# PSUM bank layout for round sums, transposes and messages in the GNN kernel, with a fifth pick bank and split table and output stores

A Trainium2 kernel in raw Bass, reviewed for correctness before it was run.

## The reference

~~~python
import numpy as np
import jax
import jax.numpy as jnp
def _softmax(x, axis=-1):
    return jax.nn.softmax(x, axis=axis)
def _gelu(x):
    return jax.nn.gelu(x, approximate=True)
def _silu(x):
    return jax.nn.silu(x)
def _sigmoid(x):
    return jax.nn.sigmoid(x)
def _layernorm(x, axis=-1, eps=1e-05):
    m = jnp.mean(x, axis=axis, keepdims=True)
    v = jnp.var(x, axis=axis, keepdims=True)
    return (x - m) / jnp.sqrt(v + eps)
def _scatter_add(tgt, idx, src, axis=0):
    return tgt.at[idx].add(src)
def _segment_sum(src, seg, n):
    return jax.ops.segment_sum(src, seg, n)
kernel_name = 'mk_gnn_preln_d1_gnn_r8_5a7bb6'
def setup_inputs(seed: int=0):
    np.random.seed(seed)
    _w = jnp.asarray
    def _rec_inputs():
        import jax
        import jax.numpy as jnp
        _gk = jax.random.key(seed)
        x = 0.0001712 + 1 * jax.random.normal(jax.random.fold_in(_gk, 1), (12500, 16), jnp.float32)
        src = jax.random.randint(jax.random.fold_in(_gk, 2), (400000,), 0, 12500, jnp.int32)
        dst = jax.random.randint(jax.random.fold_in(_gk, 3), (400000,), 0, 12500, jnp.int32)
        _o = jnp.argsort(dst, stable=True)
        src = src[_o]
        dst = dst[_o]
        edge_attr_8 = 0.000714719 + 1.00021 * jax.random.normal(jax.random.fold_in(_gk, 11), (400000, 8), jnp.float32)
        return (x, src, dst, edge_attr_8)
    x, src, dst, edge_attr_8 = _rec_inputs()
    def _L0_gnn_setup():
        import jax, jax.numpy as jnp
        import numpy as np
        N_NODES = 6250
        N_EDGES = 50000
        D = 16
        E_FEAT = 8
        N_LAYERS = 3
        BN_EPS = 1e-05
        def _nnconv(x, src, dst, edge_attr, ew, eb, rw, rb):
            W = (edge_attr @ ew + eb).reshape(edge_attr.shape[0], x.shape[1], rw.shape[1])
            xj = x[src]
            msg = jnp.einsum('ei,eio->eo', xj, W)
            agg = jax.ops.segment_sum(msg, dst, num_segments=x.shape[0])
            return agg + x @ rw + rb
        def _batchnorm(x, gamma, beta):
            mean = jnp.mean(x, axis=0)
            var = jnp.mean(jnp.square(x - mean), axis=0)
            return (x - mean) * jax.lax.rsqrt(var + BN_EPS) * gamma + beta
        key = jax.random.key(seed)
        ks = jax.random.split(key, 12)
        x = jax.random.normal(ks[0], (N_NODES, D), dtype=jnp.float32)
        edge_index = jax.random.randint(ks[1], (2, N_EDGES), 0, N_NODES, dtype=jnp.int64)
        edge_attr = jax.random.normal(ks[2], (N_EDGES, E_FEAT), dtype=jnp.float32)
        s = 0.1
        edge_w = jax.random.normal(ks[3], (N_LAYERS, E_FEAT, D * D), dtype=jnp.float32) * s
        edge_b = jax.random.normal(ks[4], (N_LAYERS, D * D), dtype=jnp.float32) * s
        root_w = jax.random.normal(ks[5], (N_LAYERS, D, D), dtype=jnp.float32) * s
        root_b = jax.random.normal(ks[6], (N_LAYERS, D), dtype=jnp.float32) * s
        bn_gamma = jnp.ones((N_LAYERS - 1, D), dtype=jnp.float32)
        bn_beta = jnp.zeros((N_LAYERS - 1, D), dtype=jnp.float32)
        pred_w = jax.random.normal(ks[7], (D, D), dtype=jnp.float32) * s
        pred_b = jax.random.normal(ks[8], (D,), dtype=jnp.float32) * s
        return {'x': x, 'edge_index': edge_index, 'edge_attr': edge_attr, 'edge_w': edge_w, 'edge_b': edge_b, 'root_w': root_w, 'root_b': root_b, 'bn_gamma': bn_gamma, 'bn_beta': bn_beta, 'pred_w': pred_w, 'pred_b': pred_b}
    _L0_gnn_all = _L0_gnn_setup()
    _L0_gnn_in = {k: v for k, v in _L0_gnn_all.items() if k in ('edge_w', 'edge_b', 'root_w', 'root_b', 'bn_gamma', 'bn_beta', 'pred_w', 'pred_b')}
    del _L0_gnn_all
    return {'x': x, 'src': src, 'dst': dst, 'edge_attr_8': edge_attr_8, 'L0_gnn_edge_w': _L0_gnn_in['edge_w'], 'L0_gnn_edge_b': _L0_gnn_in['edge_b'], 'L0_gnn_root_w': _L0_gnn_in['root_w'], 'L0_gnn_root_b': _L0_gnn_in['root_b'], 'L0_gnn_bn_gamma': _L0_gnn_in['bn_gamma'], 'L0_gnn_bn_beta': _L0_gnn_in['bn_beta'], 'L0_gnn_pred_w': _L0_gnn_in['pred_w'], 'L0_gnn_pred_b': _L0_gnn_in['pred_b']}
def reference(x, src, dst, edge_attr_8, L0_gnn_edge_w, L0_gnn_edge_b, L0_gnn_root_w, L0_gnn_root_b, L0_gnn_bn_gamma, L0_gnn_bn_beta, L0_gnn_pred_w, L0_gnn_pred_b):
    import jax
    import jax.numpy as jnp
    def _L0_gnn_ref(x, edge_index, edge_attr, edge_w, edge_b, root_w, root_b, bn_gamma, bn_beta, pred_w, pred_b):
        import jax, jax.numpy as jnp
        import numpy as np
        N_NODES = 6250
        N_EDGES = 50000
        D = 16
        E_FEAT = 8
        N_LAYERS = 3
        BN_EPS = 1e-05
        def _nnconv(x, src, dst, edge_attr, ew, eb, rw, rb):
            W = (edge_attr @ ew + eb).reshape(edge_attr.shape[0], x.shape[1], rw.shape[1])
            xj = x[src]
            msg = jnp.einsum('ei,eio->eo', xj, W)
            agg = jax.ops.segment_sum(msg, dst, num_segments=x.shape[0])
            return agg + x @ rw + rb
        def _batchnorm(x, gamma, beta):
            mean = jnp.mean(x, axis=0)
            var = jnp.mean(jnp.square(x - mean), axis=0)
            return (x - mean) * jax.lax.rsqrt(var + BN_EPS) * gamma + beta
        src, dst = (edge_index[0], edge_index[1])
        h = x
        for i in range(N_LAYERS - 1):
            h = _nnconv(h, src, dst, edge_attr, edge_w[i], edge_b[i], root_w[i], root_b[i])
            h = _batchnorm(h, bn_gamma[i], bn_beta[i])
            h = jax.nn.relu(h)
        h = _nnconv(h, src, dst, edge_attr, edge_w[-1], edge_b[-1], root_w[-1], root_b[-1])
        h = jax.nn.relu(h)
        return h @ pred_w + pred_b
    edge_index = jnp.stack([src, dst])
    h = jnp.maximum(_layernorm(x, axis=-1), 0.0)
    x = x + _L0_gnn_ref(h, edge_index, edge_attr_8, L0_gnn_edge_w, L0_gnn_edge_b, L0_gnn_root_w, L0_gnn_root_b, L0_gnn_bn_gamma, L0_gnn_bn_beta, L0_gnn_pred_w, L0_gnn_pred_b)
    return x
_drawn_inputs = setup_inputs
def setup_inputs(seed=0):
    import zlib
    import numpy as np
    out = dict(_drawn_inputs(seed))
    spreads = {'L0_gnn_bn_gamma': (1.0, 0.2), 'L0_gnn_bn_beta': (0.0, 0.1)}
    factors = {'L0_gnn_root_b': 7.314}
    for name, (base, spread) in spreads.items():
        noise = np.random.default_rng([zlib.crc32(name.encode()), seed]).standard_normal(out[name].shape)
        drawn = base * np.exp(spread * noise) if base else spread * noise
        out[name] = jnp.asarray(drawn.astype(out[name].dtype))
    for name, factor in factors.items():
        out[name] = (out[name] * factor).astype(out[name].dtype)
    return out
~~~

## The kernel before

This version passed the check below.

Parts that the change does not touch are left out, as marked.

~~~python
from contextlib import ExitStack
import concourse.bass as bass
from concourse import mybir
P = 128
ALU = mybir.AluOpType
ACT = mybir.ActivationFunctionType
AX_X = mybir.AxisListType.X
F32 = mybir.dt.float32
F32R = mybir.dt.float32r
I16 = mybir.dt.int16
I32 = mybir.dt.int32
U8 = mybir.dt.uint8
TILES = 25
RUN = 5
BLOCKS = TILES // RUN
PICKS = (10, 10, 11, 10)
MOST = max(PICKS)
FOLD = 4
FINE = 28
ROWS = 448
PASSES = 2 * FOLD - 1
BANKS = 4
SLOTS = 5
PAIR = 2
GANG = 4
SPAN = 100
SHIFTS = 4
QUAD = 4
MERGE_AT = 3
SEND_AT = 8
HALF = MOST - 5
KEYS = 3
TURNS = 3
BREATH = 7
TRIPLE = 3
WIN = 32
FAR_WIN = 112
NODE_P = 125
ROOM = 4
SUB = 4
EPS = 1e-5
PARTS_OF_ROWS = (0, 15, 21, 25)
ROOT_AT = 17
NORM_AT = 20
SPREAD_P = 120
CREDIT = SLOTS
def gnn_kernel(nc, x, src, dst, edge_attr, edge_w, edge_b, root_w, root_b, gamma, beta, pred_w, pred_b, out):
    N, D = x.shape
    E, F = edge_attr.shape
    L = edge_w.shape[0]
    FD = F * D
    GE = P * TILES
    G = E // GE
    BODIES = G // SLOTS
    PER = N // NODE_P
    CHUNKS = PER // SUB
    CN = NODE_P * SUB
    NB = G * BLOCKS
    R = -(-NB // GANG)
    QROUNDS = QUAD * BLOCKS // GANG
    FAR = -(-N // FAR_WIN)
# ... lines 62 to 64 left out
    SELW = FINE * D
    HALF_P = P // 2
    PLACES = FINE * ROWS
    assert SELW <= 512 and PLACES >= N and 2 * ROWS == PASSES * P
    table = nc.dram_tensor("node_table", [PLACES, D], F32, kind="Internal").ap()
    keys = nc.dram_tensor("edge_keys", [G, MOST * P], I16, kind="Internal").ap()
# ... lines 71 to 85 left out
    with ExitStack() as ctx:
        def sb(name, shape, dt=F32):
            return ctx.enter_context(nc.sbuf_tensor(name, shape, dt))
        def ps(name, shape):
            return ctx.enter_context(nc.psum_tensor(name, shape, F32))
        def sem(name):
            return ctx.enter_context(nc.semaphore(name))
        idx = [sb(f"idx{u}", [P, TILES - min(PICKS)], I32) for u in range(SLOTS)]
        ea = [sb(f"ea{u}", [P, TILES, F]) for u in range(SLOTS)]
        WIDTH = D + FD
# ... lines 96 to 117 left out
        NODES = FOLD * SELW
# ... lines 119 to 126 left out
        KEYED = MOST * P
        USED = max(PER * D, NODES)
# ... lines 129 to 133 left out
        SOURCES = (BLOCKS - BLOCKS // 2) * RUN * P
# ... lines 135 to 163 left out
        LAST_OF_FIRST = L * G - 1 - (L * G - 1) % TRIPLE
        assert CHUNKS * NODE_P <= TILES * WIDTH and LAST_OF_FIRST < L * G - 1
        ENDS = [0, 7, 13, 19, CHUNKS]
# ... lines 167 to 193 left out
            distance[i][:].rearrange("p a b -> p (a b)").bitcast(dt)[:, 0:n]
            for i, dt, n in ((0, I32, RUN), (1, F32, RUN * F), (2, F32, RUN)))
        far_ea = far_ea.rearrange("p (j f) -> p j f", f=F)
        far_hot = spread[:].rearrange("p a b c -> p (a b c)")[:, 0:RUN * FAR_WIN].rearrange("p (j w) -> p j w", w=FAR_WIN)
        far_z = z[0][0:FAR_WIN, :]
        far_zT = zT[:].rearrange("p q w -> p (q w)")[:, 0:FAR_WIN]
        far_zxT = zxT[:].rearrange("p q w -> p (q w)")[:, 0:FAR_WIN]
        far_col = sb("far_col", [P, 1])
        far_col_i = sb("far_col_i", [P, 1], I32)
        bank = [ps(f"bank{i}", [P, 512]) for i in range(8)]
        QUADS = -(-G // QUAD)
        p_z = [bank[i][:, 0:D + FD] for i in range(PAIR)]
        p_zT = [bank[2][:, i * 2 * SPAN:i * 2 * SPAN + SPAN] for i in range(PAIR)]
        p_zxT = [bank[2][0:D, i * 2 * SPAN + SPAN:(i + 1) * 2 * SPAN] for i in range(PAIR)]
        assert PAIR * 2 * SPAN <= 512
        p_agg = [bank[2][q % GANG * WIN:q % GANG * WIN + D, q // GANG * SPAN:(q // GANG + 1) * SPAN]
                 for q in range(QROUNDS)]
        p_far, p_far_agg = bank[0][0:FAR_WIN, 0:D + FD], bank[1][0:D, 0:FAR_WIN]
        p_farT, p_farxT = bank[2][:, 0:FAR_WIN], bank[2][0:D, FAR_WIN:2 * FAR_WIN]
        p_sel = [bank[3 + i][:, 0:SELW] for i in range(BANKS)]
        p_t = [bank[i][0:NODE_P, 0:SUB * D].rearrange("p (m d) -> p m d", d=D) for i in range(TURNS)]
        WIDE = TILES * F
        assert PAIR * WIDE + FAR_WIN <= 512
        p_ea = [bank[7][:, i * WIDE:(i + 1) * WIDE].rearrange("p (j f) -> p j f", f=F) for i in range(PAIR)]
        p_col = bank[7][:, PAIR * WIDE:PAIR * WIDE + FAR_WIN]
        p_pred = [bank[i][0:NODE_P, :].rearrange("p (m d) -> p m d", d=D) for i in range(len(ENDS) - 1)]
        p_norm = bank[6][0:NODE_P, 0:2 * D]
        p_r = [bank[i][0:D, 0:CN].rearrange("d (m p) -> d m p", m=SUB) for i in range(TURNS, 2 * TURNS)]
        p_root = [bank[TURNS + i // GANG][i % GANG * WIN:i % GANG * WIN + D, 0:CN].rearrange("d (m p) -> d m p", m=SUB)
                  for i in range(2 * GANG)]
        s_const = sem("const_loaded")
        s_dst = sem("dst_loaded")
# ... lines 226 to 286 left out
        s_res = sem("results_ready")
        s_out = sem("output_written")
        s_mark = sem("wait_passed")
        s_fgo = sem("far_group_begun")
        s_fload = sem("far_edges_loaded")
        s_fgath = sem("far_gathered")
        s_fprod = sem("far_products_ready")
        s_fv = sem("far_vector_step")
        s_fhot = sem("far_onehot_ready")
        s_fseg = sem("far_segments_summed")
        s_fz = sem("far_sums_copied")
        s_fT = sem("far_sums_transposed")
        s_fzT = sem("far_transposed_copied")
        s_fmm = sem("far_messages_ready")
        s_fadd = sem("far_messages_added")
        block = ctx.enter_context(nc.Block())
        def table_written(layer):
            return 2 * 16 + layer * (len(PARTS_OF_ROWS) - 1) * 16
        def chunk_of(c):
            return agg[:, 0:N].rearrange("d (p m) -> d m p", m=PER)[:, bass.ds(c * SUB, SUB), :]
        def run_of(c):
            return agg[:, c * CN:(c + 1) * CN].rearrange("d (m p) -> d m p", m=SUB)
        def bodies(eng):
            for b in range(BODIES):
                yield b, b == 0, b == BODIES - 1
        def node_chunks(eng, n0):
            for c in range(CHUNKS):
                yield c, c % SLOTS, n0 + c
        def rounds_done(g):
            return R if g == G - 1 else BLOCKS * (g + 1) // GANG
        def rounds_of(g):
            return range(rounds_done(g - 1) if g else 0, rounds_done(g))
        def stepped(k):
            return k // G * R + rounds_done(k % G)
        def summed(k):
            return k // G * R + -(-(k % G + 1) * BLOCKS // GANG)
        def quad_rounds(q):
            return range(q * QROUNDS, min((q + 1) * QROUNDS, R))
        def landed(eng, layer, g):
            done = sum(fetches(i) for i in range(g % SLOTS, g + 1, SLOTS))
            every = sum(fetches(i) for i in range(g % SLOTS, G, SLOTS))
            eng.wait_ge(s_gath[g % SLOTS], (layer * every + done) * 16)
        def strips(k, of_act):
            return [i for i in range(GANG) if (i == GANG - 1 or (i == GANG - 2 and k % 2 == 1)) == of_act]
        def strips_until(k, of_act):
            return sum(len(strips(i, of_act)) for i in range(k + 1))
        def strip(k, i):
            here = slice(ENDS[k], ENDS[k + 1])
            return (last_h[i * WIN:i * WIN + D, here, :],
                    agg[:, 0:N].rearrange("d (p c i) -> d i c p", i=SUB, c=CHUNKS)[:, i, here, :])
        def ends_quad(g):
            return g % QUAD == QUAD - 1 or g == G - 1
        def apart(eng):
            eng.sem_inc(s_mark, 1)
        def farthest(eng):
            eng.wait_ge(s_flag, 1)
            return eng.value_load(far_i[0:1, 0:1], min_val=0, max_val=N + WIN)
        @block.sync
        def _(sp):
            for some in slice(0, SPREAD_P), slice(SPREAD_P, NODE_P):
                sp.dma_start(x_nm[some, :, :], x.rearrange("(p m) d -> p m d", m=PER)[some, :, :]).then_inc(s_x, 16)
            sp.dma_start(w_all[:], edge_w.rearrange("l f (i o) -> (f i) l o", o=D)).then_inc(s_const, 16)
            sp.dma_start(eb_all[:], edge_b.rearrange("l (i o) -> i l o", o=D)).then_inc(s_const, 16)
# ... lines 350 to 353 left out
            sp.dma_start(pw[:], pred_w).then_inc(s_const, 16)
            sp.dma_start(pb[:], pred_b[None, :].to_broadcast([NODE_P, D])).then_inc(s_const, 16)
            def write_table(layer):
                by_node = table[0:N, :].rearrange("(p m) d -> p m d", m=PER)
                if layer == 0:
                    sp.wait_ge(s_rows, 1)
                    for some in slice(0, SPREAD_P), slice(SPREAD_P, NODE_P):
                        sp.dma_start(by_node[some, :, :], rows[some, :, :]).then_inc(s_table, 16)
                else:
                    for k in range(len(PARTS_OF_ROWS) - 1):
                        sp.wait_ge(s_rows, 1 + (layer - 1) * (len(PARTS_OF_ROWS) - 1) + k + 1)
                        here = slice(PARTS_OF_ROWS[k] * SUB, PARTS_OF_ROWS[k + 1] * SUB)
                        sp.dma_start(by_node[:, here, :], rows[:, here, :]).then_inc(s_table, 16)
                sp.wait_ge(s_table, table_written(layer))
                sp.wait_ge(s_padw, 16)
                by_row = table.rearrange("(r f) d -> r (f d)", f=FINE)
                whole = (FOLD - 1) * P
                sp.dma_start(nodes_raw[:, 0:FOLD - 1, :, :].rearrange("p k f d -> p k (f d)"),
                             by_row[0:whole, :].rearrange("(k p) x -> p k x", p=P)).then_inc(s_nload, 16)
                for i in range(2):
                    sp.dma_start(nodes_raw[i * HALF_P:(i + 1) * HALF_P, FOLD - 1, :, :].rearrange("p f d -> p (f d)"),
                                 by_row[whole:ROWS, :]).then_inc(s_nload, 16)
            def load_far(layer):
                with sp.Fori(0, NB) as n:
                    sp.wait_ge(s_fgo, layer * NB + n + 1)
# ... lines 379 to 389 left out
            def load_keys(layer, b, u):
                sp.wait_ge(s_keyd, 16)
                sp.wait_ge(s_low, (layer * G + b * SLOTS) * 2 + (2 * u + 2 * CREDIT - 2))
                g = b * SLOTS + u
                sp.dma_start(key[u % KEYS][:, first_pick(g):MOST, :].rearrange("p t e -> p (t e)"),
                             keys[g:g + 1, first_pick(g) * P:MOST * P].to_broadcast([P, picks(g) * P])).then_inc(s_key[u], 16)
            AHEAD = 2
            def load_others(layer):
# ... lines 398 to 403 left out
                if layer == L - 1:
                    sp.wait_ge(s_node, (layer * 2 + 1) * CHUNKS + CREDIT)
                    sp.dma_start(last_x, x.rearrange("(p m) d -> p m d", m=PER)).then_inc(s_last_x, 16)
                far = farthest(sp)
                with sp.If(far > WIN - 1):
# ... lines 409 to 418 left out
                load_keys(0, 0, u)
            for layer in range(L - 1):
                load_others(layer)
                for u in range(SLOTS):
                    load_edges(layer + 1, 0, u)
                for u in range(AHEAD):
                    load_keys(layer + 1, 0, u)
                write_table(layer + 1)
            load_others(L - 1)
            for k in range(len(ENDS) - 1):
                sp.wait_ge(s_res, k + 1)
                here = slice(ENDS[k] * SUB, ENDS[k + 1] * SUB)
                sp.dma_start(out.rearrange("(p m) d -> p m d", m=PER)[:, here, :], rows[:, here, :]).then_inc(s_out, 16)
            sp.wait_ge(s_out, (len(ENDS) - 1) * 16)
        @block.gpsimd
        def _(pool):
            pool.iota(col_i, [[1, P]], base=0, channel_multiplier=0).then_inc(s_iota, 1)
            pool.iota(row_i[:], [[0, 1]], base=0, channel_multiplier=1).then_inc(s_iota, 1)
            for k in range(FOLD):
                pool.iota(low_id_i[:, k:k + 1], [[0, 1]], base=k * P, channel_multiplier=1).then_inc(s_iota, 1)
            def gather_far(layer):
                with pool.Fori(0, NB) as n:
                    pool.wait_ge(s_fload, (layer * NB + n) * 32 + 32)
                    apart(pool)
                    for j in range(RUN):
                        pool.indirect_dma_start(
# ... lines 445 to 447 left out
            def gather(layer):
                pool.wait_ge(s_table, table_written(layer))
                apart(pool)
                for b in range(BODIES):
# ... lines 452 to 474 left out
        def _(dve):
# ... lines 476 to 508 left out
            step(nc.vector.tensor_tensor(squares, rows, rows, ALU.mult))
            nc.vector.tensor_reduce(ln_v[:], squares, AX_X, ALU.add).then_inc(s_var, 1)
            dve.wait_ge(s_std, 1)
            step(nc.vector.reciprocal(ln_r[:], ln_v[:]))
            ln_rb = ln_r[:].unsqueeze(2).to_broadcast([NODE_P, PER, D])
            step(nc.vector.tensor_tensor(rows, rows, ln_rb, ALU.mult))
            nc.vector.tensor_scalar(rows, rows, 0.0, None, ALU.max).then_inc(s_rows, 1)
            dve.wait_ge(s_src, 16)
            spans = [(slice(MOST - 2 * RUN, MOST), by_tile[:, SOURCES // (RUN * P) - 2:, :, :].rearrange("g a j p -> g a j p"), RUN)]
# ... lines 518 to 529 left out
            step(nc.vector.tensor_scalar(fine_f, fine_f, float(FINE), None, ALU.is_ge))
            nc.vector.tensor_tensor(key16, fine_f, place.bitcast(I32), ALU.add).then_inc(s_key16, 1)
            dve.wait_ge(s_key16, 1)
            step(nc.vector.tensor_scalar(place, key16, float(FINE), None, ALU.mult))
# ... lines 534 to 536 left out
            for c in range(-(-MOST // GANG)):
                some = min(GANG, MOST - c * GANG)
                dve.wait_ge(s_fineT, c + 1)
                nc.vector.tensor_copy(fine[:, :, c * GANG:c * GANG + some].rearrange("p g t -> p t g"),
                                      bank[c][:, 0:some * G].rearrange("p (t g) -> p t g", g=G)).then_inc(s_fine, 1)
            dve.wait_ge(s_dst, 32)
            step(nc.vector.tensor_copy(dst_at, dst_at.bitcast(I32)))
# ... lines 544 to 581 left out
            def root_sums(layer):
                for c, u, n in node_chunks(dve, layer * 2 * CHUNKS):
                    dve.wait_ge(s_root, n + (1 + CREDIT))
                    nc.vector.tensor_scalar(run_of(c), p_root[c % len(p_root)], rb_all[:, bass.ds(layer, 1)], None,
                                            ALU.add).then_inc(s_node, 1)
                dve.wait_ge(s_node, (layer * 2 + 1) * CHUNKS + CREDIT)
                apart(dve)
            def segments_far(layer):
                with dve.Fori(0, NB) as n:
# ... lines 591 to 593 left out
                    nc.vector.tensor_scalar(far_rel, dst_rel[:, bass.ds(n, 1), :].rearrange("p n j -> p (n j)"),
                                            float(FAR_WIN - WIN), None, ALU.add).then_inc(s_fv, 1)
                    nc.vector.tensor_scalar(far_col[:], base_f[:, bass.ds(n, 1)], float(WIN - FAR_WIN), None,
                                            ALU.add).then_inc(s_fv, 1)
                    dve.wait_ge(s_fload, m0 * 32 + 32)
                    dve.wait_ge(s_fgath, m0 * (16 * RUN) + 16 * RUN)
                    products(x_far, x_far[:, :, 0:D], far_ea).then_inc(s_fprod, 1)
                    with dve.Fori(0, FAR) as w:
                        m = m0 * FAR + w
                        dve.wait_ge(s_fv, done + w * 3 + 2)
                        nc.vector.tensor_scalar(far_rel, far_rel, -float(FAR_WIN), None, ALU.add).then_inc(s_fv, 1)
                        nc.vector.tensor_scalar(far_col[:], far_col[:], float(FAR_WIN), float(N), ALU.add,
                                                ALU.min).then_inc(s_fv, 1)
# ... lines 607 to 613 left out
                        dve.wait_ge(s_fmm, m + 1)
                        nc.vector.tensor_tensor(here, here, p_far_agg, ALU.add).then_inc(s_fadd, 1)
                        dve.wait_ge(s_fadd, m + 1)
                        apart(dve)
# ... lines 618 to 659 left out
            def take_picks(layer, b, u, half):
# ... lines 661 to 666 left out
                for t in range(t0, t1):
                    n = before + t - first_pick(k % G)
                    dve.wait_ge(s_pick, n + 1)
                    nc.vector.tensor_tensor(
                        spread[:, t - t0, :, :],
                        mask[k % PAIR][:, t, :].unsqueeze(1).to_broadcast([P, D, FINE]),
                        p_sel[n % BANKS].rearrange("p (d f) -> p d f", d=D), ALU.mult).then_inc(s_taken, 1)
                dve.wait_ge(s_taken, n + 1)
                nc.vector.tensor_reduce(xg[u % SLOTS][:, TILES - MOST + t0:TILES - MOST + t1, :],
                                        spread[:, 0:t1 - t0, :, :], AX_X, ALU.add).then_inc(s_xg, 1)
            def multiply_picked(layer, b, u):
                k = layer * G + b * SLOTS + u
# ... lines 679 to 684 left out
            def multiply_fetched(layer, b, u):
                k = layer * G + b * SLOTS + u
                landed(dve, layer, b * SLOTS + u)
                here = slice(0, fetches(k % G))
                products(xw[k % TRIPLE][:, here, :], xg[u][:, here, :],
                         p_ea[k % PAIR][:, here, :]).then_inc(s_prod, 1)
            def set_merges(layer, g):
                for r in rounds_of(g):
                    n = layer * R + r
                    if n >= SHIFTS:
                        dve.wait_ge(s_T, n - SHIFTS + 1)
                    nc.vector.tensor_scalar(merge[r % SHIFTS][:], p_col[:, 0:SPAN], slide[:, r:r + 1], None,
                                            ALU.is_equal).then_inc(s_merge, 1)
            def read_bases(rounds):
                return [dve.value_load(base_i[0:1, r:r + 1], min_val=0, max_val=N - 1) for r in rounds]
            def add_quad(layer, q, bases):
                rounds = quad_rounds(q)
                dve.wait_ge(s_mm, layer * QUADS + q + 1)
                for r, base in zip(rounds, bases):
                    here = agg[:, bass.ds(base, SPAN)]
                    dve.wait_ge(s_add, layer * R + r + CREDIT)
                    nc.vector.tensor_tensor(here, here, p_agg[r % QROUNDS], ALU.add).then_inc(s_add, 1)
            def copy_features(layer, b, u):
                body = layer * BODIES + b + u // SLOTS
                k = layer * G + b * SLOTS + u
                u = u % SLOTS
                dve.wait_ge(s_idx[u], body * 32 + 32)
                dve.wait_ge(s_prod, k + CREDIT - 1)
                nc.vector.tensor_copy(p_ea[k % PAIR], ea[u][:]).then_inc(s_ea, 1)
            def segments(layer):
                copy_features(layer, 0, 0)
                set_masks(layer, 0, 0)
                set_masks(layer, 0, 1)
                take_picks(layer, 0, 0, 0)
                take_picks(layer, 0, 0, 1)
                for b, first, last in bodies(dve):
                    for u in range(SLOTS):
                        another = not (last and u == SLOTS - 1)
                        g = b * SLOTS + u
                        ended = quad_rounds((g - 1) // QUAD) if g and ends_quad(g - 1) else range(0)
                        under_picked = (len(ended) + 1) // 2
                        multiply_picked(layer, b, u)
# ... lines 727 to 740 left out
                if layer == L - 1:
                    dve.wait_ge(s_last_x, 16)
                    nc.vector.tensor_tensor(last_x, last_x, pb[:].unsqueeze(1).to_broadcast([NODE_P, PER, D]),
                                            ALU.add).then_inc(s_shift, 1)
                add_quad(layer, QUADS - 1, read_bases(quad_rounds(QUADS - 1)))
                dve.wait_ge(s_add, layer * R + (R + CREDIT))
                apart(dve)
                far = farthest(dve)
# ... lines 749 to 761 left out
            BN_STEPS = 4 + 2 * (len(PARTS_OF_ROWS) - 1)
            for layer in range(L - 1):
# ... lines 764 to 788 left out
                for k in range(len(PARTS_OF_ROWS) - 1):
                    dve.wait_ge(s_node, (layer * 2 + 1) * CHUNKS + PARTS_OF_ROWS[k + 1] + CREDIT)
                    here = rows[:, PARTS_OF_ROWS[k] * SUB:PARTS_OF_ROWS[k + 1] * SUB, :]
                    link(nc.vector.tensor_tensor(here, here, scale.to_broadcast(here.shape), ALU.mult))
                    link(nc.vector.tensor_tensor(here, here, shift.to_broadcast(here.shape), ALU.add))
                    nc.vector.tensor_scalar(here, here, 0.0, None, ALU.max).then_inc(s_rows, 1)
                assert taken[0] == BN_STEPS
                compare_targets(layer + 1, 0, 0)
# ... lines 797 to 800 left out
            def finish(k):
                here = slice(ENDS[k] * SUB, ENDS[k + 1] * SUB)
                dve.wait_ge(s_pred, k + 1)
                nc.vector.tensor_tensor(rows[:, here, :], p_pred[k][:, 0:here.stop - here.start, :], last_x[:, here, :],
                                        ALU.add).then_inc(s_res, 1)
            dve.wait_ge(s_shift, 1)
            dve.wait_ge(s_clear, 1)
# ... lines 808 to 815 left out
        def _(act):
            act.dma_start(src_rows, src.rearrange("(g e) -> g e", g=G)[:, GE - SOURCES:GE]).then_inc(s_src, 16)
            act.wait_ge(s_var, 1)
            nc.scalar.activation(ln_v[:], ln_v[:], ACT.Sqrt, bias=eps[0:NODE_P, :], scale=1.0 / D).then_inc(s_std, 1)
            act.dma_start(dst_at.bitcast(I32)[:, NB // 2:NB, :],
                          dst_b[NB // 2:NB, :, :].rearrange("n p j -> p n j")).then_inc(s_dst, 16)
            act.wait_ge(s_rows, 1)
            for cb in range(CHUNKS // SLOTS):
# ... lines 824 to 826 left out
                for u in range(SLOTS):
                    c = cb * SLOTS + u
                    nc.scalar.activation(stage[u], rows[:, bass.ds(c * SUB, SUB), :], ACT.Copy).then_inc(s_stage, 1)
                for u in range(SLOTS):
                    c = cb * SLOTS + u
                    act.wait_ge(s_chT, cb * SLOTS + (u + 1))
                    nc.scalar.activation(chunk_of(c), p_r[u % TURNS], ACT.Copy).then_inc(s_first, 1)
            act.wait_ge(s_first, CHUNKS)
            def normed(number, **norm):
                for c, u, n in node_chunks(act, number * CHUNKS):
                    act.wait_ge(s_root, n + 1)
                    nc.scalar.activation(hT[u][:], run_of(c), ACT.Relu, **norm).then_inc(s_hT, 1)
            normed(0)
            def copy_rounds(layer, g):
                for r in rounds_of(g):
                    n = layer * R + r
                    act.wait_ge(s_round, n + 1)
                    if n >= PAIR:
                        act.wait_ge(s_T, n - PAIR + 1)
                    nc.scalar.activation(z[r % PAIR][:], p_z[r % PAIR], ACT.Copy).then_inc(s_z, 1)
            def copy_transposed(layer, rounds):
                if rounds:
                    act.wait_ge(s_T, layer * R + rounds[-1] + 1)
                for r in rounds:
                    n = layer * R + r
                    if r % QROUNDS == 0 and n:
                        act.wait_ge(s_mm, layer * QUADS + r // QROUNDS)
                    nc.scalar.activation(zT[:, r % QROUNDS, :], p_zT[n % PAIR], ACT.Copy)
                    nc.scalar.activation(zxT[:, r % QROUNDS, :], p_zxT[n % PAIR], ACT.Copy).then_inc(s_zT, 1)
            def copy_segments_far(layer):
                with act.Fori(0, NB) as n:
                    with act.Fori(0, FAR) as w:
                        m = (layer * NB + n) * FAR + w
                        act.wait_ge(s_fseg, m + 1)
                        nc.scalar.activation(far_z, p_far, ACT.Copy).then_inc(s_fz, 1)
                        act.wait_ge(s_fT, m + 1)
                        nc.scalar.activation(far_zT, p_farT, ACT.Copy)
                        nc.scalar.activation(far_zxT, p_farxT, ACT.Copy).then_inc(s_fzT, 1)
            def compare_keys(layer, b, u, half, between=None):
                body = layer * BODIES + b + u // SLOTS
                k = layer * G + b * SLOTS + u
# ... lines 868 to 885 left out
            def copy_picked_rows(layer, b, u):
# ... lines 887 to 890 left out
                taken = slice(fetches(k % G), TILES)
                nc.scalar.activation(xw[k % TRIPLE][:, taken, 0:D], xg[u][:, taken, :], ACT.Copy).then_inc(s_xc, 1)
            def copy_fetched_rows(layer, b, u):
                k = layer * G + b * SLOTS + u
                landed(act, layer, b * SLOTS + u)
                here = slice(0, fetches(k % G))
                nc.scalar.activation(xw[k % TRIPLE][:, here, 0:D], xg[u][:, here, :], ACT.Copy).then_inc(s_xc, 1)
            def copy_segments(layer):
                for u, half in ((0, 0), (0, 1), (1, 0), (1, 1)):
# ... lines 900 to 917 left out
            for layer in range(L - 1):
                copy_segments(layer)
                for c, u, n in node_chunks(act, (layer * 2 + 1) * CHUNKS):
                    if c == ROOT_AT:
                        act.wait_ge(s_var, layer + 2)
                        nc.scalar.activation(bn_d[:], bn_m[:, 1:2], ACT.Sqrt, bias=eps[0:D, :]).then_inc(s_std, 1)
                    act.wait_ge(s_root, n + (1 + CREDIT))
                    nc.scalar.activation(rows[:, bass.ds(c * SUB, SUB), :], p_t[u % TURNS], ACT.Copy).then_inc(s_node, 1)
                act.wait_ge(s_bn, layer + 1)
                normed(layer * 2 + 2, bias=bn_b[:], scale=bn_a[:])
# ... lines 928 to 935 left out
        def _(pe):
# ... lines 937 to 944 left out
            def find_bases():
# ... lines 946 to 953 left out
                nc.tensor.matmul(bank[2][:, P:P + G], ones[0:G, :], low_d[:, GANG * G:NB], start=True,
                                 stop=True).then_inc(s_baseT, 1)
                pe.wait_ge(s_base, 3)
                nc.tensor.transpose(bank[0][0:1, 0:P], far_p[:], ident[:]).then_inc(s_baseT, 1)
            for cb in range(CHUNKS // SLOTS):
                if cb == CHUNKS // SLOTS - 2:
                    find_bases()
                for u in range(SLOTS):
# ... lines 962 to 964 left out
                    for m in range(SUB):
                        last = nc.tensor.transpose(p_r[u % TURNS][:, m, :], stage[u][:, m, :],
                                                   ident[0:NODE_P, 0:NODE_P])
                    last.then_inc(s_chT, 1)
            pe.wait_ge(s_first, CHUNKS)
            def root_products(layer):
                pe.wait_ge(s_w, layer + 1)
                apart(pe)
                for c, u, n in node_chunks(pe, layer * 2 * CHUNKS):
                    pe.wait_ge(s_hT, layer * CHUNKS + c + 1)
                    pe.wait_ge(s_node, max(n - len(p_root) + 1, n - c) + CREDIT)
                    nc.tensor.matmul(p_root[c % len(p_root)], rw_now[:], hT[u][:], start=True, stop=True).then_inc(s_root, 1)
            root_products(0)
            def sum_round(layer, r):
                n = layer * R + r
                if n >= PAIR:
                    pe.wait_ge(s_z, n - PAIR + 1)
                blocks = range(r * GANG, min((r + 1) * GANG, NB))
                for j in range(RUN):
                    for at in blocks:
                        g, t, c = at // BLOCKS, at % BLOCKS * RUN + j, at % GANG
                        done = nc.tensor.matmul(p_z[r % PAIR][c * WIN:(c + 1) * WIN, :], hot[g % TRIPLE][:, t, :],
                                                xw[(layer * G + g) % TRIPLE][:, t, :], start=j == 0, stop=j == RUN - 1)
                done.then_inc(s_round, 1)
            def segment_sums_far(layer):
                with pe.Fori(0, NB) as n:
                    pe.wait_ge(s_fprod, layer * NB + n + 1)
                    apart(pe)
                    with pe.Fori(0, FAR) as w:
                        m = (layer * NB + n) * FAR + w
                        pe.wait_ge(s_fhot, m + 1)
                        for j in range(RUN):
                            last = nc.tensor.matmul(p_far, far_hot[:, j, :], x_far[:, j, :], start=j == 0,
                                                    stop=j == RUN - 1)
                        last.then_inc(s_fseg, 1)
                        pe.wait_ge(s_fz, m + 1)
                        nc.tensor.transpose(p_farT, far_z[:, D:D + FD], ident[0:FAR_WIN, 0:FAR_WIN])
                        nc.tensor.transpose(p_farxT, far_z[:, 0:D], ident[0:FAR_WIN, 0:FAR_WIN]).then_inc(s_fT, 1)
                        pe.wait_ge(s_fzT, m + 1)
                        nc.tensor.matmul(p_far_agg, w_now[:], far_zT, start=True, stop=False)
                        nc.tensor.matmul(p_far_agg, eb_now[:], far_zxT, start=False, stop=True).then_inc(s_fmm, 1)
            def pick(layer, b, u, t):
                k = layer * G + b * SLOTS + u
                for half, tiles in enumerate(parts(k % G)):
                    if t == tiles.start:
                        pe.wait_ge(s_low, k * 2 + (half + 1 + 2 * CREDIT))
                place_in_all = picks_before(k) + t - first_pick(k % G)
                if place_in_all >= BANKS:
                    pe.wait_ge(s_taken, place_in_all - BANKS + 1)
                for i in range(PASSES):
                    last = nc.tensor.matmul(
                        p_sel[place_in_all % BANKS], low_hot[:, i // 2, t, :],
                        nodes[:, i, :, :].rearrange("p d f -> p (d f)"), start=i == 0, stop=i == PASSES - 1)
                last.then_inc(s_pick, 1)
            def transpose_round(layer, r):
                n = layer * R + r
                pe.wait_ge(s_merge, n + 1)
                nc.tensor.matmul(p_zT[n % PAIR], z[r % PAIR][:, D:D + FD], merge[r % SHIFTS][:], start=True, stop=True)
                nc.tensor.matmul(p_zxT[n % PAIR], z[r % PAIR][:, 0:D], merge[r % SHIFTS][:], start=True, stop=True).then_inc(s_T, 1)
            def transpose_rounds(layer, rounds):
                if rounds:
                    n, after = layer * R + rounds[0], layer * R + rounds[-1] + 1
                    pe.wait_ge(s_z, after)
                    if n:
                        pe.wait_ge(s_zT, n)
                    pe.wait_ge(s_add, layer * R + rounds[-1] - rounds[-1] % QROUNDS + CREDIT)
                for r in rounds:
                    transpose_round(layer, r)
            def messages_of(layer, q):
                rounds = quad_rounds(q)
                count = len(rounds)
                pe.wait_ge(s_zT, layer * R + rounds[-1] + 1)
                for first in range(0, count, GANG):
                    some = range(first, min(first + GANG, count))
                    for q in some:
                        nc.tensor.matmul(p_agg[q], w_now[:], zT[:, q, :], start=True, stop=False)
                    for q in some:
                        last = nc.tensor.matmul(p_agg[q], eb_now[:], zxT[:, q, :], start=False, stop=True)
                last.then_inc(s_mm, 1)
            def segment_sums(layer):
                pe.wait_ge(s_nodes, layer + 1)
                apart(pe)
                pe.wait_ge(s_node, (layer * 2 + 1) * CHUNKS + CREDIT)
                apart(pe)
                for t in range(first_pick(0), MOST):
                    pick(layer, 0, 0, t)
                for b, first, last in bodies(pe):
                    for u in range(SLOTS):
                        g = b * SLOTS + u
                        k = layer * G + g
                        ended = rounds_of(g - 1) if g else range(0)
                        for t in range(MOST):
                            if not (last and u == SLOTS - 1) and t >= first_pick(g + 1):
# ... lines 1058 to 1063 left out
                        pe.wait_ge(s_xc, 2 * k + 2)
                        pe.wait_ge(s_prod, k + (1 + CREDIT))
                        for r in rounds_of(g):
                            sum_round(layer, r)
# ... lines 1068 to 1073 left out
            for layer in range(L - 1):
                segment_sums(layer)
                pe.wait_ge(s_sum, layer + 1)
                for c, u, n in node_chunks(pe, (layer * 2 + 1) * CHUNKS):
                    pe.wait_ge(s_node, n + (CREDIT - 1))
                    apart(pe)
                    for m in range(SUB):
                        last = nc.tensor.transpose(p_t[u % TURNS][:, m, :], chunk_of(c)[:, m, :], ident[0:D, 0:D])
                    last.then_inc(s_root, 1)
                    if c == NORM_AT:
                        pe.wait_ge(s_diag, layer + 1)
                        nc.tensor.matmul(p_norm, ones[0:D, 0:NODE_P], bn_diag[:], start=True, stop=True).then_inc(s_norm, 1)
                root_products(layer + 1)
            segment_sums(L - 1)
            for k in range(len(ENDS) - 1):
                pe.wait_ge(s_relu_act, strips_until(k, True))
                pe.wait_ge(s_relu_dve, strips_until(k, False))
                for c in range(ENDS[k], ENDS[k + 1]):
                    at = (c - ENDS[k]) * SUB
                    last = nc.tensor.matmul(p_pred[k][:, at:at + SUB, :], last_h[:, c, :], pw_diag[:], start=True, stop=True)
                last.then_inc(s_pred, 1)
def kernel(**inputs):
# ... lines 1096 to 1108 left out
    for name, a in laid.items():
        a = _np.ascontiguousarray(a)
        arrays[f"in_{name}"] = a
        args.append(nc.dram_tensor(f"in_{name}", a.shape, _mybir.dt.from_np(a.dtype), kind="ExternalInput").ap())
    o = nc.dram_tensor("out_x", w["x"].shape, _mybir.dt.float32, kind="ExternalOutput").ap()
# ... lines 1114 to 1117 left out
~~~

## The change

The change frees PSUM bank 2 for a fifth pick buffer, so the tensor engine can run further ahead of the vector engine. The transposed sums and the message sums move into the unused columns of banks 0 and 1, beside the round sums. `side_of` puts each quad's messages in the bank that the next round does not use, and `sum_round` takes over the waits that keep the engines apart per bank. Table and output stores are split into 120 and 5 partitions, so that the larger part spreads over more DMA engines.

~~~diff
--- before.py
+++ after.py
@@ -18,9 +18,9 @@
 FOLD = 4
 FINE = 28
 ROWS = 448
 PASSES = 2 * FOLD - 1
-BANKS = 4
+BANKS = 5
 SLOTS = 5
 PAIR = 2
 GANG = 4
 SPAN = 100
@@ -202,16 +202,17 @@
         far_col_i = sb("far_col_i", [P, 1], I32)
         bank = [ps(f"bank{i}", [P, 512]) for i in range(8)]
         QUADS = -(-G // QUAD)
         p_z = [bank[i][:, 0:D + FD] for i in range(PAIR)]
-        p_zT = [bank[2][:, i * 2 * SPAN:i * 2 * SPAN + SPAN] for i in range(PAIR)]
-        p_zxT = [bank[2][0:D, i * 2 * SPAN + SPAN:(i + 1) * 2 * SPAN] for i in range(PAIR)]
-        assert PAIR * 2 * SPAN <= 512
-        p_agg = [bank[2][q % GANG * WIN:q % GANG * WIN + D, q // GANG * SPAN:(q // GANG + 1) * SPAN]
-                 for q in range(QROUNDS)]
+        SIDE = D + FD
+        assert SIDE + 2 * SPAN <= 512
+        p_zT = [bank[i][:, SIDE:SIDE + SPAN] for i in range(PAIR)]
+        p_zxT = [bank[i][0:D, SIDE + SPAN:SIDE + 2 * SPAN] for i in range(PAIR)]
+        p_agg = [[bank[i][q % GANG * WIN:q % GANG * WIN + D, SIDE + q // GANG * SPAN:SIDE + (q // GANG + 1) * SPAN]
+                  for q in range(QROUNDS)] for i in range(PAIR)]
         p_far, p_far_agg = bank[0][0:FAR_WIN, 0:D + FD], bank[1][0:D, 0:FAR_WIN]
         p_farT, p_farxT = bank[2][:, 0:FAR_WIN], bank[2][0:D, FAR_WIN:2 * FAR_WIN]
-        p_sel = [bank[3 + i][:, 0:SELW] for i in range(BANKS)]
+        p_sel = [bank[2 + i][:, 0:SELW] for i in range(BANKS)]
         p_t = [bank[i][0:NODE_P, 0:SUB * D].rearrange("p (m d) -> p m d", d=D) for i in range(TURNS)]
         WIDE = TILES * F
         assert PAIR * WIDE + FAR_WIN <= 512
         p_ea = [bank[7][:, i * WIDE:(i + 1) * WIDE].rearrange("p (j f) -> p j f", f=F) for i in range(PAIR)]
@@ -300,9 +301,9 @@
         s_fmm = sem("far_messages_ready")
         s_fadd = sem("far_messages_added")
         block = ctx.enter_context(nc.Block())
         def table_written(layer):
-            return 2 * 16 + layer * (len(PARTS_OF_ROWS) - 1) * 16
+            return 2 * 16 + layer * (len(PARTS_OF_ROWS) - 1) * 2 * 16
         def chunk_of(c):
             return agg[:, 0:N].rearrange("d (p m) -> d m p", m=PER)[:, bass.ds(c * SUB, SUB), :]
         def run_of(c):
             return agg[:, c * CN:(c + 1) * CN].rearrange("d (m p) -> d m p", m=SUB)
@@ -333,8 +334,10 @@
         def strip(k, i):
             here = slice(ENDS[k], ENDS[k + 1])
             return (last_h[i * WIN:i * WIN + D, here, :],
                     agg[:, 0:N].rearrange("d (p c i) -> d i c p", i=SUB, c=CHUNKS)[:, i, here, :])
+        def side_of(q):
+            return ((q + 1) * QROUNDS + 1) % PAIR
         def ends_quad(g):
             return g % QUAD == QUAD - 1 or g == G - 1
         def apart(eng):
             eng.sem_inc(s_mark, 1)
@@ -362,9 +365,10 @@
                 else:
                     for k in range(len(PARTS_OF_ROWS) - 1):
                         sp.wait_ge(s_rows, 1 + (layer - 1) * (len(PARTS_OF_ROWS) - 1) + k + 1)
                         here = slice(PARTS_OF_ROWS[k] * SUB, PARTS_OF_ROWS[k + 1] * SUB)
-                        sp.dma_start(by_node[:, here, :], rows[:, here, :]).then_inc(s_table, 16)
+                        for some in slice(0, SPREAD_P), slice(SPREAD_P, NODE_P):
+                            sp.dma_start(by_node[some, here, :], rows[some, here, :]).then_inc(s_table, 16)
                 sp.wait_ge(s_table, table_written(layer))
                 sp.wait_ge(s_padw, 16)
                 by_row = table.rearrange("(r f) d -> r (f d)", f=FINE)
                 whole = (FOLD - 1) * P
@@ -427,10 +431,12 @@
             load_others(L - 1)
             for k in range(len(ENDS) - 1):
                 sp.wait_ge(s_res, k + 1)
                 here = slice(ENDS[k] * SUB, ENDS[k + 1] * SUB)
-                sp.dma_start(out.rearrange("(p m) d -> p m d", m=PER)[:, here, :], rows[:, here, :]).then_inc(s_out, 16)
-            sp.wait_ge(s_out, (len(ENDS) - 1) * 16)
+                for some in slice(0, SPREAD_P), slice(SPREAD_P, NODE_P):
+                    sp.dma_start(out.rearrange("(p m) d -> p m d", m=PER)[some, here, :], rows[some, here, :]
+                                 ).then_inc(s_out, 16)
+            sp.wait_ge(s_out, (len(ENDS) - 1) * 2 * 16)
         @block.gpsimd
         def _(pool):
             pool.iota(col_i, [[1, P]], base=0, channel_multiplier=0).then_inc(s_iota, 1)
             pool.iota(row_i[:], [[0, 1]], base=0, channel_multiplier=1).then_inc(s_iota, 1)
@@ -702,9 +708,9 @@
                 dve.wait_ge(s_mm, layer * QUADS + q + 1)
                 for r, base in zip(rounds, bases):
                     here = agg[:, bass.ds(base, SPAN)]
                     dve.wait_ge(s_add, layer * R + r + CREDIT)
-                    nc.vector.tensor_tensor(here, here, p_agg[r % QROUNDS], ALU.add).then_inc(s_add, 1)
+                    nc.vector.tensor_tensor(here, here, p_agg[side_of(q)][r % QROUNDS], ALU.add).then_inc(s_add, 1)
             def copy_features(layer, b, u):
                 body = layer * BODIES + b + u // SLOTS
                 k = layer * G + b * SLOTS + u
                 u = u % SLOTS
@@ -844,16 +850,15 @@
                     if n >= PAIR:
                         act.wait_ge(s_T, n - PAIR + 1)
                     nc.scalar.activation(z[r % PAIR][:], p_z[r % PAIR], ACT.Copy).then_inc(s_z, 1)
             def copy_transposed(layer, rounds):
-                if rounds:
-                    act.wait_ge(s_T, layer * R + rounds[-1] + 1)
                 for r in rounds:
                     n = layer * R + r
+                    act.wait_ge(s_T, n + 1)
                     if r % QROUNDS == 0 and n:
                         act.wait_ge(s_mm, layer * QUADS + r // QROUNDS)
-                    nc.scalar.activation(zT[:, r % QROUNDS, :], p_zT[n % PAIR], ACT.Copy)
-                    nc.scalar.activation(zxT[:, r % QROUNDS, :], p_zxT[n % PAIR], ACT.Copy).then_inc(s_zT, 1)
+                    nc.scalar.activation(zT[:, r % QROUNDS, :], p_zT[r % PAIR], ACT.Copy)
+                    nc.scalar.activation(zxT[:, r % QROUNDS, :], p_zxT[r % PAIR], ACT.Copy).then_inc(s_zT, 1)
             def copy_segments_far(layer):
                 with act.Fori(0, NB) as n:
                     with act.Fori(0, FAR) as w:
                         m = (layer * NB + n) * FAR + w
@@ -978,8 +983,12 @@
             def sum_round(layer, r):
                 n = layer * R + r
                 if n >= PAIR:
                     pe.wait_ge(s_z, n - PAIR + 1)
+                    pe.wait_ge(s_zT, n - PAIR + 1)
+                q_sent = (r - 2) // QROUNDS if r >= 2 else -1
+                if q_sent >= 1:
+                    pe.wait_ge(s_add, layer * R + q_sent * QROUNDS + CREDIT)
                 blocks = range(r * GANG, min((r + 1) * GANG, NB))
                 for j in range(RUN):
                     for at in blocks:
                         g, t, c = at // BLOCKS, at % BLOCKS * RUN + j, at % GANG
@@ -1018,29 +1027,26 @@
                 last.then_inc(s_pick, 1)
             def transpose_round(layer, r):
                 n = layer * R + r
                 pe.wait_ge(s_merge, n + 1)
-                nc.tensor.matmul(p_zT[n % PAIR], z[r % PAIR][:, D:D + FD], merge[r % SHIFTS][:], start=True, stop=True)
-                nc.tensor.matmul(p_zxT[n % PAIR], z[r % PAIR][:, 0:D], merge[r % SHIFTS][:], start=True, stop=True).then_inc(s_T, 1)
+                nc.tensor.matmul(p_zT[r % PAIR], z[r % PAIR][:, D:D + FD], merge[r % SHIFTS][:], start=True, stop=True)
+                nc.tensor.matmul(p_zxT[r % PAIR], z[r % PAIR][:, 0:D], merge[r % SHIFTS][:], start=True, stop=True).then_inc(s_T, 1)
             def transpose_rounds(layer, rounds):
                 if rounds:
-                    n, after = layer * R + rounds[0], layer * R + rounds[-1] + 1
-                    pe.wait_ge(s_z, after)
-                    if n:
-                        pe.wait_ge(s_zT, n)
-                    pe.wait_ge(s_add, layer * R + rounds[-1] - rounds[-1] % QROUNDS + CREDIT)
+                    pe.wait_ge(s_z, layer * R + rounds[-1] + 1)
                 for r in rounds:
                     transpose_round(layer, r)
             def messages_of(layer, q):
                 rounds = quad_rounds(q)
                 count = len(rounds)
+                side = side_of(q)
                 pe.wait_ge(s_zT, layer * R + rounds[-1] + 1)
                 for first in range(0, count, GANG):
                     some = range(first, min(first + GANG, count))
                     for q in some:
-                        nc.tensor.matmul(p_agg[q], w_now[:], zT[:, q, :], start=True, stop=False)
+                        nc.tensor.matmul(p_agg[side][q], w_now[:], zT[:, q, :], start=True, stop=False)
                     for q in some:
-                        last = nc.tensor.matmul(p_agg[q], eb_now[:], zxT[:, q, :], start=False, stop=True)
+                        last = nc.tensor.matmul(p_agg[side][q], eb_now[:], zxT[:, q, :], start=False, stop=True)
                 last.then_inc(s_mm, 1)
             def segment_sums(layer):
                 pe.wait_ge(s_nodes, layer + 1)
                 apart(pe)
~~~

## The check

The check is the build for the chip, then a run in the instruction-level simulator with its race detector on. The run must end, and the outputs must be finite and agree with the reference within bounds. The ways it can end:

A. it passes
B. a data race: two accesses to the same memory (SBUF, PSUM or DRAM) that nothing orders, a PSUM bank conflict among them
C. a semaphore race: a wait that different increments can meet, or an increment or clear that is not ordered with a wait and can change what the wait sees
D. deadlock or hang: instructions wait on each other for ever, whether the build finds the cycle, the simulator stops, or the run times out
E. NaN or inf turns up in an output or on the way
F. wrong values: finite, but they differ from the reference by more than the check allows
G. a read of memory that was never written or still holds another tile's data, or an access out of bounds
H. the build refuses the kernel: no space, an operand or instruction that the hardware rules do not allow, or a check of the builder such as low-precision accumulation
I. the chip stops the program with an error

## The review, before the run

Sizes: G=125, NB=625, R=157, QROUNDS=5, QUADS=32. `side_of(q)` reduces to q%2.

**Checked and found safe**
- Columns: SIDE is 144, so the layout ends at 344 of 512. `p_sel` takes banks 2 to 6, and `p_ea` and `p_col` stay in bank 7.
- Picks: PE and DVE both index `p_sel` with `% BANKS`, and PE waits `place_in_all - BANKS + 1`. Reuse is ordered at depth 5.
- Among bank 2's other users, `p_t`, the far path, the start-up bases and `p_pred` are separated from picks by waits, the `s_node`, `s_sum`, `s_base` and relu waits among them.
- Stores: each later layer adds 3·2·16 = 96 to `s_table`, and `table_written` agrees. `s_out` ends at 128. Only totals are waited on, so sharing the semaphore is sound.
- R is odd, but PE and ACT both moved from `n % PAIR` to `r % PAIR`. The layer boundary is covered by `s_sum` and `s_node`.
- Accumulation: no two groups are open together in one bank and quadrant, because PE finishes each set before the next `start=True`.
- Deadlock: `sum_round(r)` needs round r-2 transposed and copied. Even the double group 4q+3 has its predecessor transposed at `MERGE_AT`. The message step already forces ACT to copy transposes before the next round's sums.

**ACT against PE in banks 0 and 1**
`sum_round` waits on both `s_z` and `s_zT` for n-2. Transposes wait on `s_z`, and messages wait on the quad's whole `s_zT`. All are ordered.

**DVE adds against PE in banks 0 and 1**
Quad q's messages lie in bank q%2. Round 5q+5 uses the other bank, and round 5q+6 returns to bank q%2. That round needs all of quad q added, which is `s_add` at 5(q+1)+CREDIT.

The code computes `q_sent = (r - 2) // QROUNDS`. At r=5q+6 this is q, so the wait is only for 5q+CREDIT, one quad short.

In ordinary groups something else closes the gap. Quad q is added in DVE iteration 4q+4. Round 5q+6 belongs to group 4q+5, whose `pe.wait_ge(s_prod, k + (1 + CREDIT))` needs a later DVE product.

The last group differs. `rounds_done(123)` is 155 and `rounds_done(124)` is R=157, so group 124 issues rounds 155 and 156 together. Quad 30 (rounds 150 to 154) is sent in that same group into bank 0, and DVE adds it in the same iteration.

Round 156 also writes bank 0: block 624 goes to partitions 0:32. Its wait is 154//5 = 30, so `s_add` need only reach 150+CREDIT, where 155+CREDIT is required.

The `s_prod` of group 124 does not help if `multiply_fetched` precedes `add_quad`. The elided lines hide that order, but `under_picked` suggests the base reads are split between the two multiplies, with the adds after both. DVE then reads `p_agg[0]` in quadrant 0 (entries 0 and 4) with nothing ordering it against PE's write to bank 0. The bytes differ, but bank and quadrant are the same. The Trainium skill's PSUM page says such accesses collide even at disjoint columns.

After the loop, `transpose_rounds` for 155 and 156 has also lost its `s_add` wait. Round 156 writes columns 144:344 of bank 0, exactly where quad 30's messages lie. Only the position of `set_merges` relative to `add_quad` could order that pair through `s_merge`.

Using `(r - 1) // QROUNDS` would give 31 at r=156 and close both holes without a cycle.

Least trusted: the `q_sent` wait in `sum_round` at r=156.

**Numerics**
The arithmetic is unchanged, and no new unwritten reads appear.

Chances: A 0.22, B 0.67, C 0.02, D 0.04, E 0.01, F 0.02, G 0.01, H 0.01, I 0.00.
Forecast: B

## The result

The version failed with a data race.

~~~text
PsumBankConflict: PSUM bank conflict (core 0): PE WRITE(bank0) and the earlier DVE READ(bank0) both use PSUM bank 0, partitions 0-31, and nothing orders them: the earlier instruction is DVE instruction #2561 and engine PE is only synchronized with DVE instructions through #2558. Two engines may not access one 2048-byte PSUM bank within the same 32-partition quadrant at the same time, reads included and whether or not their bytes overlap (here partitions 0-15 on DVE and 0-31 on PE): the bank is one single-ported RAM per partition and the hardware does not arbitrate. On trn2 the NEFF runs to completion and NRT reports TRAINIUM_NC_ERROR_TYPE_PSUM_COLLISION (NRT_EXEC_COMPLETED_WITH_ERR, code 1004), a colliding read can return corrupted data and a colliding Activation or DVE write is mostly dropped; measured for every pairing of a PE write, an Activation read or write and a DVE read or write in one block, clean across quadrants and across banks. Order the two with a semaphore wait, or put them on different banks. (neuron-cc's scheduler fences such pairs, in a pass concourse does not run; Tile serializes the accesses to each PSUM bank.)
Prior Instruction I-28722 : DVE TensorTensor out=[dt.float32@agg_set:R[DVE_tmp_28725][[12612, 16], [1, 100]]] in=[dt.float32@agg_set:R[DVE_tmp_28725][[12612, 16], [1, 100]], dt.float32@bank0_set+144:[[512, 16], [1, 100]]] op=AluOpType.add  update:S[messages_added]++1
Current Instruction I-78766 :  PE Matmult wait:S[messages_added]>=155 out=[dt.float32@bank0_set:[[512, 32], [1, 144]]] in=[dt.float32@xbig_set+6480:[[10800, 128], [1, 144]], dt.float32@rows_room_set+640:[[1600, 128], [1, 32]]] start_tensor_calc=True stop_tensor_calc=False tile_size=(128, 32) tile_position=(0, 0) 
~~~

## The repair

A later version passed the same check. Against the failing version:

~~~diff
--- before.py
+++ after.py
@@ -979,21 +979,20 @@
                     pe.wait_ge(s_hT, layer * CHUNKS + c + 1)
                     pe.wait_ge(s_node, max(n - len(p_root) + 1, n - c) + CREDIT)
                     nc.tensor.matmul(p_root[c % len(p_root)], rw_now[:], hT[u][:], start=True, stop=True).then_inc(s_root, 1)
             root_products(0)
             def sum_round(layer, r):
                 n = layer * R + r
                 if n >= PAIR:
                     pe.wait_ge(s_z, n - PAIR + 1)
                     pe.wait_ge(s_zT, n - PAIR + 1)
-                q_sent = (r - 2) // QROUNDS if r >= 2 else -1
-                if q_sent >= 1:
-                    pe.wait_ge(s_add, layer * R + q_sent * QROUNDS + CREDIT)
+                if r > QROUNDS:
+                    pe.wait_ge(s_add, layer * R + (r - 1) // QROUNDS * QROUNDS + CREDIT)
                 blocks = range(r * GANG, min((r + 1) * GANG, NB))
                 for j in range(RUN):
                     for at in blocks:
                         g, t, c = at // BLOCKS, at % BLOCKS * RUN + j, at % GANG
                         done = nc.tensor.matmul(p_z[r % PAIR][c * WIN:(c + 1) * WIN, :], hot[g % TRIPLE][:, t, :],
                                                 xw[(layer * G + g) % TRIPLE][:, t, :], start=j == 0, stop=j == RUN - 1)
                 done.then_inc(s_round, 1)
             def segment_sums_far(layer):
                 with pe.Fori(0, NB) as n:
~~~

## Why

**The fault**

The change moves the message sums `p_agg` out of bank 2 into columns 144 and up of banks 0 and 1. Those banks already hold the round sums `p_z` in columns 0:144. A round's matmuls must therefore now wait until the vector engine has finished reading any messages in the same bank. `sum_round` gained a wait for this, but its quad is computed as `q_sent = (r - 2) // QROUNDS`.

`side_of(q)` reduces to q % 2, so quad q lies in bank q % 2. Round 5q+5 uses the other bank, and round 5q+6 is the first to return. It needs all adds of quad q, which is `s_add` at 5(q+1)+CREDIT. The code asks for 5q+CREDIT there (for nothing at q = 0), and that only proves the quads up to q-1 added.

**The message, counted out**

- The PE matmul waits for `S[messages_added]>=155`. With CREDIT = 5 this is 150 + 5, so layer 0 and `q_sent` = 30, which rounds 152 to 156 share.
- Its moving operand starts at 6480 = 3600 + 20·144. That is slot 1 of `xw`, tile 20. Its stationary operand starts at 640 = 20·32, again tile 20.
- Tile 20 with j = 0 means block offset 4 in its group. Among rounds 152 to 156 only round 156 begins so: block 624, group 124, and 124 % 3 = 1. It writes bank 0, partitions 0-31, columns 0:144.
- The DVE read is at `bank0_set+144` on 16 partitions, which is entry 0 of an even quad. At `s_add` 155 the first 150 adds (quads 0 to 29) are done, so the unordered add is quad 30's, for round 150.

The last group differs from ordinary groups. `rounds_done(123)` is 155 and R is 157, so group 124 runs rounds 155 and 156 together. In earlier quads, round 5q+6 falls in group 4q+5, whose `s_prod` wait needs a product that, as far as the printed lines show, DVE makes after the adds. That fits the report arriving only at round 156. In group 124 all the waits together bring PE only through DVE instruction #2558, and the read is #2561.

**The repair**

The active part is the new expression `(r - 1) // QROUNDS * QROUNDS + CREDIT`. At r = 156 it gives 155 + 5 = 160, so all five adds of quad 30 are finished before the matmul. In general, round 5q+6 now waits for 5(q+1)+CREDIT. This is a real ordering of the read before the write, so it cures the fault.

The guard `if r > QROUNDS` also makes round 6 wait explicitly for quad 0. The old `q_sent >= 1` skipped it. No conflict was reported there, so that part is not what removed this message.

In round 156 the same wait also stands in for the `s_add` wait that the change deleted from `transpose_rounds`, with the same value. The transposes of round 156 follow `sum_round(156)` on PE, so they too come after quad 30's adds.

The split stores, the new `table_written`, the fifth pick bank, `r % PAIR` and the `s_zT` waits are unchanged by the repair, and none of their accesses is in the report; the fifth pick bank is only the reason why the message sums moved.

**What is not settled**

The order of the DVE steps inside group 124 lies in omitted lines. Whether the transposes of round 156 would have raced with the same adds in the failing version was not run, because the check stopped first.

## On a chip

It can do harm on a chip. The Trainium skill's PSUM page says that two engines on one bank and quadrant at once raise `PSUM_COLLISION` (status 1004) even at disjoint columns, and that a colliding read mostly gets wrong data, which would here be added into `agg`. Whether the two instructions would really overlap in time is not shown.

## The review in hindsight

The review named the fault, the round and the letter. The deciding step was to put numbers into the new wait: "At r=5q+6 this is q, so the wait is only for 5q+CREDIT, one quad short." It then asked what else orders the two engines, and found that `s_prod` does so in ordinary groups but that group 124 "issues rounds 155 and 156 together".

The value 150+CREDIT it derived is the 155 in the tool's message. Block 624 on partitions 0:32 is the PE instruction reported, and entry 0 is one of the two reads it listed. Its fix, `(r - 1) // QROUNDS`, is the expression in the repair.

It had to assume that the adds come after the products in group 124, and said so. The unordered read agrees with that. The second hole, at the transposes of round 156, was neither confirmed nor refuted by the run.

## What to carry to other kernels

When a PSUM buffer moves into unused columns of a bank that another engine pair already uses, every access by another engine to the quadrants of that bank which the new reader reads needs ordering against it, reads included, even though the bytes are disjoint. Work out the first trip that returns to the bank, and check that the wait's value there covers the last read and not the one a round of reuse earlier. Then do the same for the last, short trip of the loop, where work of two trips can fall together and an unrelated wait no longer hides a count that is too low.
